# A change to a kernel

A Trainium2 kernel in raw Bass. Each change is traced through the code before it is run; then its result is given, and at the end why.

## The inputs

From the reference program:

~~~python
kernel_name = 'mk_perceiver_d2_seqx_r8_3d9806'
~~~

The reference program's inputs, by name, type and shape:

~~~text
x: float32 [32, 32, 128]
ctx_1024: float32 [32, 257, 128]
L0_attn_Wk: float32 [128, 128]
L0_attn_Wv: float32 [128, 128]
L0_attn_Wr: float32 [128, 128]
L0_attn_Wo: float32 [128, 128]
L0_attn_time_decay: float32 [128]
L0_attn_time_first: float32 [128]
L0_attn_time_mix_key: float32 [128]
L0_attn_time_mix_value: float32 [128]
L0_attn_time_mix_receptance: float32 [128]
L0_ffn_shared_up: float32 [512, 128]
L0_ffn_shared_gate: float32 [512, 128]
L0_ffn_shared_down: float32 [128, 512]
L0_ffn_routed_up: float32 [7, 512, 128]
L0_ffn_routed_gate: float32 [7, 512, 128]
L0_ffn_routed_down: float32 [7, 128, 512]
L0_ffn_router_w: float32 [7, 128]
L1_xattn_w1: float32 [128, 512]
L1_xattn_b1: float32 [512]
L1_xattn_w2: float32 [512, 128]
L1_xattn_b2: float32 [128]
L1_xattn_g1: float32 [128]
L1_xattn_beta1: float32 [128]
L1_xattn_g2: float32 [128]
L1_xattn_beta2: float32 [128]
L1_xattn_g3: float32 [128]
L1_xattn_beta3: float32 [128]
L1_attn_Wq: float32 [128, 128]
L1_attn_bq: float32 [128]
L1_attn_Wk: float32 [128, 128]
L1_attn_bk: float32 [128]
L1_attn_Wv: float32 [128, 128]
L1_attn_bv: float32 [128]
L1_attn_Wo: float32 [128, 128]
L1_attn_bo: float32 [128]
L1_attn_Whel: float32 [16, 64, 8]
L1_attn_bhel: float32 [16, 64]
L1_ffn_gate: float32 [128, 16]
L1_ffn_W1: float32 [16, 128, 256]
L1_ffn_b1: float32 [16, 256]
L1_ffn_W2: float32 [16, 256, 128]
L1_ffn_b2: float32 [16, 128]
~~~

## The kernel

This version passes the check below. Parts that the changes do not touch are left out, as marked.

~~~python
import math
from contextlib import ExitStack
import concourse.bass as bass
from concourse import mybir
F32 = mybir.dt.float32
F32R = mybir.dt.float32r
BF16 = mybir.dt.bfloat16
I32 = mybir.dt.int32
ALU = mybir.AluOpType
ACT = mybir.ActivationFunctionType
AX = mybir.AxisListType
P = 128
NSEQ, T, D = 32, 32, 128
NT = NSEQ * T // P
HT = NT // 2
HN = HT * P
SPT = P // T
SPH = SPT * HT
S = 257
EPS = 1e-5
NE0, FF0, TOP0 = 8, 512, 2
NE1, FF1, TOP1 = 16, 256, 3
FFD = 512
NH, HD, HP = 16, 8, 32
NEG = -1e38
LN2 = math.log(2.0)
QF = float(HD) ** 0.5 / HP
VECS = [("tmk", 1), ("tmv", 1), ("tmr", 1), ("td", 1), ("tf", 1), ("db1", FFD // P), ("bqE", 2), ("bkE", 2), ("bqD", 4), ("bkD", 4),
        ("b1m", NE1 * FF1 // P)]
MATS = [("Wk", D), ("Wv", D), ("Wr", D), ("Wo", D), ("router", NE0 - 1), ("dw1", FFD), ("dw2", FFD),
        ("WqE", D), ("WkE", D), ("WvT", D), ("WoT", D), ("Whel", NH // 2 * 2 * P), ("WqD", 4 * P), ("WkD", 4 * P),
        ("gate", NE1)]
ROWS = [("g1", D), ("be1", D), ("g2", D), ("be2", D), ("g3", D), ("be3", D), ("b2", D), ("bv", D), ("bo", D)]
CONSTS = [("ident", P), ("causal", P), ("seq4", SPT), ("slot4", SPT * HD), ("biaslo", 1), ("maskA", 1), ("maskB", 1),
          ("newseq", T), ("rev0", NE0 - 1), ("rev1", NE1), ("sel0", NE0 + 1), ("sel1", NE1)]
def offsets(table):
    at, out = 0, {}
    for name, width in table:
        out[name] = (at, width)
        at += width
    return out, at
VEC_AT, VEC_W = offsets(VECS)
MAT_AT, MAT_W = offsets(MATS)
ROW_AT, ROW_W = offsets(ROWS)
CON_AT, CON_W = offsets(CONSTS)
def build(nc, d):
    with ExitStack() as ctx:
        def sb(name, shape, dt=F32):
            return ctx.enter_context(nc.sbuf_tensor(name, shape, dt))
        def sem(name):
            return ctx.enter_context(nc.semaphore(name))
        turn = [ctx.enter_context(nc.psum_tensor(f"turn{k}", [P, 512], F32)) for k in range(2)]
        pair = [ctx.enter_context(nc.psum_tensor(f"pair{k}", [P, 2, 512], F32)) for k in range(3)]
# ... lines 54 to 63 left out
        X = sb("X", [P, NT, D])
        Y = sb("Y", [P, NT, D])
        Y2b = sb("Y2b", [P, NT * D + 8])
        Y2 = Y2b[:, 0:NT * D].rearrange("p (t h) -> p t h", t=NT)
        YT = sb("YT", [P, NT * P])
# ... lines 69 to 75 left out
        with nc.sbuf_tensor("arena", [P, NSEQ * (S + 2 * D)], F32) as arena:
# ... lines 77 to 95 left out
        def slot(k, n=1):
            return work[:, k * HN:(k + n) * HN]
        def vcol(name, k=0, n=1):
            return vec[:, VEC_AT[name][0] + k:VEC_AT[name][0] + k + n]
        def mcol(name, k=0, n=None):
            a, w = MAT_AT[name]
            return mat[:, a + k:a + k + (w if n is None else n)]
        def rcol(name):
            return row[:, ROW_AT[name][0]:ROW_AT[name][0] + D]
        def ccol(name):
            return con[:, CON_AT[name][0]:CON_AT[name][0] + CON_AT[name][1]]
        def half(buf, h):
            return buf[:, h * HT:(h + 1) * HT, :].rearrange("p t h -> p (t h)")
        def yt(h):
            return YT[:, h * HN:(h + 1) * HN]
        def blk(ap, i):
            return ap[:, i * P:(i + 1) * P]
        ident = ccol("ident")
        cprobs = lambda t: work[:, t * 260:t * 260 + S]
# ... lines 115 to 121 left out
        rw = lambda h: rexp(h, 0)
        xc = slot(0)
        act_out, prod = [slot(1), slot(2)], [slot(3), slot(4), slot(9), slot(10)]
        moe_copy = lambda h: slot(5 + h)
        g3f = work[0:3 * NE1, 7 * HN:9 * HN]
        sprob, spT, smask = (lambda h: slot(11 + h)), (lambda h: slot(13 + h)), (lambda h: slot(15 + h))
        hid = lambda h: slot(4 * h, 4)
        HEL = [(u // 4, u % 4) for u in range(8)]
        aslot = lambda k: arena[:, k * HN:(k + 1) * HN]
        rot = lambda n: aslot(n % 8)
        dot_q, dot_k = (lambda u: aslot(8 + u % 2)), (lambda u, k: aslot(10 + 2 * k + u % 2))
        rslot = lambda k: arena_r[:, k * HN:(k + 1) * HN]
        qe_h, qe_l = (lambda h, w: rslot(22 + 4 * h + 2 * w)), (lambda h, w: rslot(23 + 4 * h + 2 * w))
        sq = lambda m: slot(4 + 2 * (m % 2), 2)
        n2 = lambda m: slot(8 + m % 2)
        sx, ex, ets = (lambda u: slot(10 + u % 2)), (lambda u: slot(12 + u % 2)), (lambda u: slot(14 + u % 2))
        oT = lambda h: slot(16)
        hsum, hm = (lambda u: hstat[:, 16 * (u % 2):16 * (u % 2) + 16]), hstat[:, 32:48]
        vb_at = [Y2b[:, 0:HN], Y2b[:, HN:2 * HN], arena[:, 30 * HN:31 * HN], arena[:, 31 * HN:32 * HN],
                 wraw[:, 0:HN], wraw[:, HN:2 * HN], wraw[:, 2 * HN:3 * HN], slot(17)]
        vb = lambda t: vb_at[t]
        bias_at, ones = [ph[0], ph[1], pl[0]], pl[1]
        def hel_bias(k):
            r, c = (0, k) if k < 12 else (32, k - 12)
            return bias_at[c // 4][r:r + 2, (c % 4) * P:(c % 4 + 1) * P], ones[r:r + 2, :]
        def own_banks(rows):
            return pair[2][rows, :, :].rearrange("p j (i k t) -> p j i k t", i=2, k=2)[:, :, :, :, rows]
        def own_scores(u, p, rows):
            return sx(u)[rows, :].rearrange("p (i j k t) -> p j i k t", i=4, j=2, k=2)[:, :, 2 * p:2 * p + 2]
        def whel(parts, k):
            return parts[k // 12][:, (k % 12) * P:(k % 12 + 1) * P]
        def parts_of(w):
            return gpart[:, 0:NT * 3 * w].rearrange("p (t n) -> p t n", t=NT)
        x_loaded, con_loaded, par_loaded, zl_loaded = sem("x_loaded"), sem("con_loaded"), sem("par_loaded"), sem("zl_loaded")
        z_loaded = [sem(f"z_loaded{t}") for t in range(NT)]
        dve_step, act_step, pool_step = sem("dve_step"), sem("act_step"), sem("pool_step")
        const_ready = sem("const_ready")
        eps_ready, n_var, n_inv = sem("eps_ready"), sem("n_var"), sem("n_inv")
        tok_ready = sem("tok_ready")
        tr_done = sem("tr_done")
        feat_ready = sem("feat_ready")
        y_hi, y_lo = sem("y_hi"), sem("y_lo")
        c_scores, c_max, c_probs, c_last, c_ptr, c_pT, c_out, c_x = (
            sem("c_" + n) for n in ("scores", "max", "probs", "last", "ptr", "pT", "out", "x"))
        r_decay = sem("r_decay")
        r_ymix, r_mix, r_kvr, r_kv, r_er, r_max, r_arg, r_parg, r_exp, r_ev, r_rw, r_out = (
            sem("r_" + n) for n in ("ymix", "mix", "kvr", "kv", "er", "max", "arg", "parg", "exp", "ev", "rw", "out"))
        m_logits, m_shift, m_exp, m_parts, m_gT, m_g3 = (
            sem("m_" + n) for n in ("logits", "shift", "exp", "parts", "gT", "g3"))
        a_scores, a_masked, a_prob, a_out, a_y2 = (sem("a_" + n) for n in ("scores", "masked", "prob", "out", "y2"))
        f_h, f_relu, f_out, f_sum = (sem("f_" + n) for n in ("h", "relu", "out", "sum"))
        h_w, bias_loaded, h_bias = sem("h_w"), sem("bias_loaded"), sem("h_bias")
        h_e, h_eh, h_ec, h_hel, h_sq, h_n2, h_inv, h_norm, h_d, h_dq, h_dk, h_v, h_vb = (
            sem("h_" + n) for n in ("e", "eh", "ec", "hel", "sq", "n2", "inv", "norm", "d", "dq", "dk", "v", "vb"))
        h_s, h_sxa, h_sxd, h_sub, h_exp, h_sum, h_et, h_ets, h_pv, h_o, h_out, h_x = (
            sem("h_" + n) for n in ("s", "sxa", "sxd", "sub", "exp", "sum", "et", "ets", "pv", "o", "out", "x"))
        moe = [{n: sem(f"moe{k}_{n}") for n in (
            "wload", "whi", "wsplit", "gbc", "xcm", "xch", "xcp", "gate", "mm", "act", "mul", "hi", "prod", "down",
            "accdone", "copied", "back", "x")} for k in range(2)]
        stored = sem("stored")
        NF0, NF1 = FF0 // P, FF1 // P
        STEPS0 = [(k, h, f) for k in range(2) for h in range(2) for f in range(NF0)]
        STEPS1 = [(k, h, f) for k in range(4) for h in range(2) for f in range(NF1)]
        FREE0 = {"mul": 2, "prod": 4, "down": 2, "xcm": 2, "mm": 2 * NF0}
        FREE1 = {"mul": 2 * NF1, "prod": 4, "down": 4, "act": 4}
        WC = FF0
        WCH0, WCH1 = W0C // WC, W1C // WC
        ph4 = [b[:, 0:HN] for b in ph] + [b[:, W1C:W1C + HN] for b in wh]
        pl4 = [b[:, 0:HN] for b in pl] + [b[:, W1C:W1C + HN] for b in wl]
        def bodies(eng, n, body):
            with eng.Fori(0, n - 1) as i:
                body(i, False)
            body(n - 1, True)
        def own_wait(eng):
            eng.nop(nofuse=True)
        block = ctx.enter_context(nc.Block())
        @block.sync
        def _(sp):
# ... lines 200 to 210 left out
            for k, (w, cols, n) in enumerate(((d["w0"], W0C, NE0), (d["w1"], W1C, NE1 // 2))):
                m = moe[k]
                if k == 1:
                    sp.wait_ge(moe[0]["wsplit"], NE0 * WCH0)
                    sp.dma_start(wraw[0:34, :], d["hbias"]).then_inc(bias_loaded, 16)
                    sp.wait_ge(h_pv, len(HEL))
                sp.dma_start(wraw[:, 0:cols], w[0]).then_inc(m["wload"], 16)
# ... lines 218 to 222 left out
            for h in range(2):
                sp.wait_ge(moe[1]["x"], h + 1)
                sp.dma_start(ov[:, h * HT:(h + 1) * HT, :], X[:, h * HT:(h + 1) * HT, :]).then_inc(stored, 16)
            sp.wait_ge(stored, 32)
        @block.tensor
        def _(pe):
            turns = [0]
            def turn4(src):
                n = turns[0]
                turns[0] += 1
                pe.wait_ge(tok_ready, n + 1)
                if n >= 2:
                    pe.wait_ge(feat_ready, n - 1)
                for i in range(HT):
                    last = pe.transpose(blk(bank[n % 2], i), src(i), ident)
                last.then_inc(tr_done, 1)
                return n + 1
            def mm3(out, ah, al, bh, bl, start, stop):
                pe.matmul(out, ah, bh, start=start, stop=False)
                pe.matmul(out, ah, bl, start=False, stop=False)
                return pe.matmul(out, al, bh, start=False, stop=stop)
            def cross(call):
                def scores(t):
                    u = NT * call + t
                    pe.wait_ge(z_loaded[t], 32)
                    if u >= 2:
                        pe.wait_ge(c_last, u - 1)
                    for j in range(SPT):
                        b = SPT * t + j
                        last = pe.matmul(bank[2 + u % 2][T * j:T * j + T, 0:S], YT[:, b * T:(b + 1) * T], zT[:, b, :],
                                         start=True, stop=True)
                    last.then_inc(c_scores, 1)
                def turn_probs(t):
                    u = NT * call + t
                    pe.wait_ge(c_last, u + 1)
                    if u >= 2:
                        pe.wait_ge(c_pT, u - 1)
                    b = bank[4 + u % 2]
                    for c in range(2):
                        pe.transpose(blk(b, c), blk(cprobs(t), c), ident)
                    pe.transpose(b[0:SPT, 2 * P:3 * P], clast(t), ident).then_inc(c_ptr, 1)
                def weigh(t):
                    u = NT * call + t
                    pe.wait_ge(c_pT, u + 1)
                    if u >= 2:
                        pe.wait_ge(c_x, u - 1)
                    o = bank[6 + u % 2]
                    pe.matmul(o[:, 0:D], clastT(t), zlast[:, t, :], start=True, stop=False, skip_group_check=True)
                    for j in range(SPT):
                        for c in range(2):
                            last = pe.matmul(o[T * j:T * j + T, 0:D], cpT(t)[:, c * P + T * j:c * P + T * j + T],
                                             z[:, SPT * t + j, c, :], start=False, stop=c == 1, skip_group_check=True)
                    last.then_inc(c_out, 1)
                scores(0)
                scores(1)
                for t in range(NT + 1):
                    if t < NT:
                        turn_probs(t)
                    if t + 2 < NT:
                        scores(t + 2)
                    if t >= 1:
                        weigh(t - 1)
            def route(name, ne, rows, call):
                for t in range(NT):
                    last = pe.matmul(bank[2][:, t * NE1:t * NE1 + ne], blk(YT, t), mcol(name), start=True, stop=True)
                last.then_inc(m_logits, 1)
                for h in range(2):
                    pe.wait_ge(m_parts, call + 1)
                    for i in range(HT):
                        last = pe.transpose(blk(bank[3 + h].bitcast(BF16), i)[0:rows, :],
                                            parts_of(rows // 3)[:, h * HT + i, :], identb[:, :])
                    last.then_inc(m_gT, 1)
            def close(acc, rows, m):
                for h in range(2):
                    last = pe.matmul(acc[h], zerob[0:rows, :], g3b[0:rows, h * HN:(h + 1) * HN], start=False, stop=True)
                last.then_inc(m["accdone"], 1)
            def turn_back(m):
                for h in range(2):
                    pe.wait_ge(m["copied"], h + 1)
                    for i in range(HT):
                        last = pe.transpose(blk(bank[2 + h], i), blk(moe_copy(h), i), ident)
                    last.then_inc(m["back"], 1)
            acc = [bank[6], bank[7]]
            def moe0():
                m = moe[0]
                ROWS = 3 * NE0
                def spread(expert, un, g):
                    h = un % 2
                    pe.wait_ge(m["xcm"], g + FREE0["xcm"] - 1)
                    own_wait(pe)
                    pe.matmul(bank[h], selb[0:ROWS, bass.ds(expert, 1)].to_broadcast([ROWS, P]),
                              g3b[0:ROWS, h * HN:(h + 1) * HN], start=True, stop=True).then_inc(m["gbc"], 1)
                def up(i, q, last=False):
                    k, h, f = STEPS0[q % len(STEPS0)]
                    expert = 2 * i + q // (2 * NF0)
# ... lines 318 to 330 left out
                def down(i, q):
                    k, h, f = STEPS0[q]
                    pe.wait_ge(m["prod"], len(STEPS0) * i + q + 1 + FREE0["prod"])
                    c = slice(2 * FF0 + f * P, 2 * FF0 + (f + 1) * P)
                    mm3(acc[h], wh[k][:, c], wl[k][:, c], ph[q % 2][:, :], pl[q % 2][:, :], False, False)\
                        .then_inc(m["down"], 1)
# ... lines 337 to 345 left out
                def body(i, last):
                    for q in range(len(STEPS0)):
                        if not last or q + 2 < len(STEPS0):
                            up(i, q + 2, last)
                        down(i, q)
# ... lines 351 to 353 left out
            def moe1():
# ... lines 355 to 360 left out
                def up(i, q):
# ... lines 362 to 364 left out
                    if f == 0:
# ... lines 366 to 369 left out
                        pe.matmul(bank[h], selb[:, bass.ds(expert + (NE0 + 1), 1)].to_broadcast([3 * NE1, P]),
                                  g3b[:, cols], start=True, stop=True).then_inc(m["gbc"], 1)
                    pe.wait_ge(m["act"], base + q - 3 + FREE1["act"])
                    a = slice((k % 2) * 2 * FF1 + f * P, (k % 2) * 2 * FF1 + (f + 1) * P)
                    mm3(bank[2 + q % 4], wh[k // 2][:, a], wl[k // 2][:, a], yTh[:, cols], yTl[:, cols], True, True)\
                        .then_inc(m["mm"], 1)
                def down(i, q):
                    k, h, f = STEPS1[q]
                    pe.wait_ge(m["prod"], len(STEPS1) * i + q + 1 + FREE1["prod"])
                    c = slice((k % 2) * 2 * FF1 + FF1 + f * P, (k % 2) * 2 * FF1 + FF1 + (f + 1) * P)
                    mm3(acc[h], wh[k // 2][:, c], wl[k // 2][:, c], ph4[q % 4], pl4[q % 4], False, False)\
                        .then_inc(m["down"], 1)
                for q in range(3):
                    up(0, q)
                def body(i, last):
                    for q in range(len(STEPS1)):
                        if not last or q + 3 < len(STEPS1):
                            up(i, q + 3)
                        down(i, q)
# ... lines 389 to 398 left out
            for h in range(2):
# ... lines 400 to 402 left out
                for g, name in enumerate(("Wk", "Wv", "Wr")):
                    pe.wait_ge(r_mix, 3 * h + g + 1)
                    last = pe.matmul(bank[2 + 3 * h + g], mcol(name), rmix(h, g), start=True, stop=True)
                last.then_inc(r_kvr, 1)
            for h in range(2):
                pe.wait_ge(r_rw, h + 1)
                for i in range(HT):
                    last = pe.matmul(blk(bank[2 + h], i), blk(rw(h), i), mcol("Wo"), start=True, stop=True)
                last.then_inc(r_out, 1)
            for h in range(2):
# ... lines 413 to 416 left out
            for h in range(2):
                n = turn4(lambda i: Y[:, h * HT + i, :])
                pe.wait_ge(feat_ready, n)
                for i in range(HT):
                    y = blk(yt(h), i)
                    last = pe.matmul(blk(bank[2 + h], i), y, y, start=True, stop=True)
                last.then_inc(a_scores, 1)
            for h in range(2):
                n = turn4(lambda i: blk(sprob(h), i))
                pe.wait_ge(feat_ready, n)
                for i in range(HT):
                    last = pe.matmul(blk(bank[6 + h], i), blk(spT(h), i), Y[:, h * HT + i, :], start=True, stop=True)
                last.then_inc(a_out, 1)
            for h in range(2):
# ... lines 431 to 434 left out
            for h in range(2):
# ... lines 436 to 439 left out
                for f in range(FFD // P):
                    u = h * (FFD // P) + f
                    if u >= 2:
                        pe.wait_ge(f_relu, u - 1)
                    pe.matmul(bank[2 + u % 2], blk(mcol("dw1"), f), yt(h), start=True, stop=True).then_inc(f_h, 1)
                pe.wait_ge(f_relu, (h + 1) * (FFD // P))
                for i in range(HT):
                    for f in range(FFD // P):
                        last = pe.matmul(blk(bank[4 + h], i), blk(hid(h), f * HT + i), blk(mcol("dw2"), f),
                                         start=f == 0, stop=f == FFD // P - 1)
                last.then_inc(f_out, 1)
            def project(h):
                parity = yt(h).rearrange("p (m c) -> p c m", c=2)
                if h == 1:
                    pe.wait_ge(h_ec, 2)
                    pe.wait_ge(h_vb, HT)
                for w, name in enumerate(("WqE", "WkE")):
                    for g in range(2):
                        for c in range(2):
                            last = pe.matmul(bank[6 + w][64 * c:64 * c + 64, g * 256:(g + 1) * 256],
                                             mcol(name, g * 64, 64), parity[:, c, :], start=True, stop=True)
                    last.then_inc(h_e, 1)
            def dots(u, w):
# ... lines 463 to 468 left out
                        pe.wait_ge(h_ets, u - 2)
                    if u >= 2:
                        pe.wait_ge(h_vb, min(HT + u - 1, NT))
                    if u == 7:
                        pe.wait_ge(feat_ready, 17)
                else:
                    if u >= 3:
                        pe.wait_ge(h_o, u - 2)
                    if u == 7:
                        pe.wait_ge(h_x, 1)
                    if u == 1:
                        pe.wait_ge(feat_ready, 16)
                mm3(bank[w], blk(xch[w], g), blk(xcl[w], g), yTh[:, cols], yTl[:, cols], True, True).then_inc(h_d, 1)
            def rotate(u, w, j):
                h, g = HEL[u]
                n, pr = 4 * u + 2 * w + j, 2 * g + j
                if n == 3:
                    pe.wait_ge(f_sum, 2)
                if n >= 4:
                    pe.wait_ge(h_norm, n - 3)
                cols = slice((pr // 4) * 256, (pr // 4 + 1) * 256)
                for c in range(2):
                    bias, one = hel_bias(2 * pr + c)
                    o = bank[2 + n % 4][:, c * 256:(c + 1) * 256]
                    pe.matmul(o, bias, one[:, 0:256], start=True, stop=False)
                    last = mm3(o, whel(wh, 2 * pr + c), whel(wl, 2 * pr + c), qe_h(h, w)[:, cols], qe_l(h, w)[:, cols],
                               False, True)
                last.then_inc(h_hel, 1)
            def score(u, p):
                if p == 0:
                    pe.wait_ge(h_norm, 4 * u + 4)
                    pe.wait_ge(h_dq, u + 1)
                    pe.wait_ge(h_dk, u + 1)
                if 2 * u + p >= 1:
                    pe.wait_ge(h_sxa, 2 * u + p)
                    pe.wait_ge(h_sxd, 2 * u + p)
                for i in range(2):
                    cols = slice((2 * p + i) * P, (2 * p + i + 1) * P)
                    for k in range(2):
                        for n, (a, b) in enumerate(((rot(4 * u + k), rot(4 * u + 2 + k)), (dot_q(u), dot_k(u, k)))):
                            for j in range(2):
                                rows = slice(64 * j, 64 * j + 64)
                                last = pe.matmul(pair[2][:, j, (2 * i + k) * P:(2 * i + k + 1) * P], a[rows, cols],
                                                 b[rows, cols], start=n == 0, stop=n == 1, skip_group_check=True)
                last.then_inc(h_s, 1)
            def turn_weights(u):
                pe.wait_ge(h_exp, u + 1)
                pe.wait_ge(h_dq, min(u + 3, 8))
                if u >= 1:
                    pe.wait_ge(h_ets, u)
                if u == 5:
                    pe.wait_ge(feat_ready, 17)
                for i in range(HT):
                    last = pe.transpose(blk(bank[0], i), blk(ex(u), i), ident)
                last.then_inc(h_et, 1)
            def weigh_values(u):
                h, g = HEL[u]
                pe.wait_ge(h_ets, u + 1)
                pe.wait_ge(h_vb, HT * (h + 1))
                pe.wait_ge(h_dk, min(u + 3, 8))
                if u >= 1:
                    pe.wait_ge(h_o, u)
                if u == 5:
                    pe.wait_ge(h_x, 1)
                for i in range(HT):
                    last = pe.matmul(blk(bank[1], i), blk(ets(u), i), blk(vb(h * HT + i), g), start=True, stop=True)
                last.then_inc(h_pv, 1)
            def values(t, b):
                by_slot = mcol("WvT").rearrange("p (g s x) -> p s g x", g=4, s=4)
                for s in range(4):
                    for j in range(SPT):
                        c = (t * SPT + j) * T
                        last = pe.matmul(b[32 * s:32 * s + 32, 32 * j:32 * j + 32], YT[:, c:c + T], by_slot[:, s],
                                         start=True, stop=True)
                last.then_inc(h_v, 1)
            def turn_results(h):
                pe.wait_ge(h_ets, 4 * h + 4 + (h == 0))
                turn4(lambda i: Y[:, h * HT + i, :])
            def project_out(h):
                pe.wait_ge(h_o, 4 * h + 4 + (h == 0))
                pe.wait_ge(feat_ready, 17 + 2 * h)
                for i in range(HT):
                    last = pe.matmul(blk(bank[1], i), blk(oT(h), i), mcol("WoT"), start=True, stop=True)
                last.then_inc(h_out, 1)
            def prepare(h):
                if h == 1:
                    pe.wait_ge(h_dk, 1)
                n = turn4(lambda i: Y[:, h * HT + i, :])
                pe.wait_ge(feat_ready, n)
                project(h)
            prepare(0)
            pe.wait_ge(h_w, 1)
            pe.wait_ge(h_bias, 1)
            for u in range(len(HEL) + 2):
                if u % 4 == 0 and u < len(HEL):
# ... lines 564 to 607 left out
        def _(act):
            count = {"turn": 0, "step": 0, "norm": 0}
            def step(ins):
                count["step"] += 1
                ins.then_inc(act_step, 1)
                act.wait_ge(act_step, count["step"])
            def copy_turned(dst):
                n = count["turn"]
                count["turn"] += 1
                act.wait_ge(tr_done, n + 1)
                act.activation(dst, bank[n % 2], ACT.Copy).then_inc(feat_ready, 1)
            def inverse_std(*halves):
                hs = slice(halves[0] * HT, (halves[-1] + 1) * HT)
                count["norm"] += 1
                act.wait_ge(n_var, count["norm"])
                step(act.activation(ry[:, hs], mv[:, hs, 1], ACT.Ln, bias=eps[:, :]))
                act.activation(ry[:, hs], ry[:, hs], ACT.Exp, scale=-0.5).then_inc(n_inv, 1)
            def round_turned(h):
                act.wait_ge(feat_ready, count["turn"])
                c = slice(h * HN, (h + 1) * HN)
                act.activation(yTh[:, c], YT[:, c], ACT.Copy).then_inc(y_hi, 1)
            scale = float(D) ** -0.5
            LN_EXP = "natural_log_exp_and_others"
# ... lines 631 to 665 left out
            def weights_hi(m, load, k, c, free):
                act.wait_ge(m["wload"], 16 * load + 16)
                if free is not None:
                    act.wait_ge(m["down"], free)
                cols = slice(c * WC, (c + 1) * WC)
                act.activation(wh[k][:, cols], wraw[:, cols], ACT.Copy).then_inc(m["whi"], 1)
# ... lines 672 to 695 left out
            bodies(act, NE0 // 2, body0)
            act.wait_ge(m["accdone"], 1)
            for h in range(2):
                act.activation(moe_copy(h), bank[6 + h], ACT.Copy).then_inc(m["copied"], 1)
# ... lines 700 to 720 left out
            for h in range(2):
                copy_turned(yt(h))
                for f in range(FFD // P):
                    u = h * (FFD // P) + f
                    act.wait_ge(f_h, u + 1)
                    act.activation(hid(h)[:, f * HN:(f + 1) * HN], bank[2 + u % 2], ACT.Relu,
                                   bias=vcol("db1", f)).then_inc(f_relu, 1)
            def squares(m):
                if m >= 2:
                    act.wait_ge(h_n2, m - 1)
                for j in range(2):
                    n = 2 * m + j
                    act.wait_ge(h_hel, n + 1)
                    act.activation(sq(m)[:, j * HN:(j + 1) * HN], bank[2 + n % 4], ACT.Square).then_inc(h_sq, 1)
            def inverse(m):
                act.wait_ge(h_n2, m + 1)
                step(act.activation(n2(m), n2(m), ACT.Ln, scale=float(2 ** 20), bias=lntiny[:, :]))
                act.activation(n2(m), n2(m), ACT.Exp, scale=-0.5, bias=(cq, ck)[m % 2][:, :]).then_inc(h_inv, 1)
            def extract(u, p):
                act.wait_ge(h_s, 2 * u + p + 1)
                if u >= 2:
                    act.wait_ge(h_exp, u - 1)
                for j in (2, 3):
                    rows = slice(T * j, T * j + T)
                    last = act.activation(own_scores(u, p, rows), own_banks(rows), ACT.Copy)
                last.then_inc(h_sxa, 1)
            def prepare(h):
                copy_turned(yt(h))
                for w, name in enumerate(("bqE", "bkE")):
                    act.wait_ge(h_e, 2 * h + w + 1)
                    for g in range(2):
                        c = slice(g * 256, (g + 1) * 256)
                        last = act.activation(qe_h(h, w)[:, c], bank[6 + w][:, c], ACT.Identity, bias=vcol(name, g))
                    last.then_inc(h_eh, 1)
                round_turned(h)
# ... lines 756 to 760 left out
            for u in range(len(HEL) + 2):
                if u < len(HEL):
                    act.wait_ge(h_d, 2 * u + 1)
                    if u >= 2:
                        act.wait_ge(h_s, 2 * u - 2)
                    act.activation(dot_q(u), bank[0], ACT.Identity, bias=vcol("bqD", u % 4)).then_inc(h_dq, 1)
                if u >= 2:
                    act.wait_ge(h_sub, u - 1)
# ... lines 769 to 800 left out
            act.activation(gq[:, :, 0:NE1], gq[:, :, 0:NE1], ACT.Exp).then_inc(m_exp, 1)
            m = moe[1]
            act.sem_inc(m["act"], FREE1["act"])
            def relu(i, q):
                base = len(STEPS1) * i
                m = moe[1]
                act.wait_ge(m["mm"], base + q + 1)
                act.wait_ge(m["mul"], base + q - 1 + FREE1["mul"])
                own_wait(act)
                k, h, f = STEPS1[q % len(STEPS1)]
                at = 4 * NF1 * i + (VEC_AT["b1m"][0] + q // (2 * NF1) * NF1 + f)
                act.activation(act_out[q % 2], bank[2 + q % 4], ACT.Relu, bias=vec[:, bass.ds(at, 1)])\
                    .then_inc(m["act"], 1)
            def body1(i, last):
                m, base = moe[1], len(STEPS1) * i
                for q in range(len(STEPS1)):
                    act.wait_ge(m["mul"], base + q + 1 + FREE1["mul"])
                    act.wait_ge(m["down"], base + q - 3 + FREE1["down"])
                    act.activation(ph4[q % 4], prod[q % 4], ACT.Copy).then_inc(m["hi"], 1)
                    if not last or q + 2 < len(STEPS1):
                        relu(i, q + 2)
            relu(0, 0)
            relu(0, 1)
            bodies(act, NE1 // 4, body1)
            act.wait_ge(m["accdone"], 1)
            for h in range(2):
                act.activation(moe_copy(h), bank[6 + h], ACT.Copy).then_inc(m["copied"], 1)
        @block.gpsimd
        def _(pool):
# ... lines 830 to 836 left out
            pool.tensor_copy(selb[:, :], con[0:3 * NE1, CON_AT["sel0"][0]:CON_AT["sel1"][0] + CON_AT["sel1"][1]])\
                .then_inc(pool_step, 1)
            pool.wait_ge(pool_step, 1)
            pool.wait_ge(par_loaded, 4 * 16)
            pool.sem_inc(const_ready, 1)
# ... lines 842 to 846 left out
                pool.wait_ge(r_arg, 3 * h + 3)
                pool.tensor_tensor(rmix(h, 0), rexp(h, 1), rmix(h, 1), ALU.mult).then_inc(r_ev, 1)
                pool.wait_ge(r_exp, 4 * h + 4)
                pool.wait_ge(r_ev, 2 * h + 1)
                pool.tensor_tensor(rmix(h, 1), rexp(h, 3), rmix(h, 1), ALU.mult).then_inc(r_ev, 1)
            def y_rest(h, n):
                pool.wait_ge(y_hi, n)
                c = slice(h * HN, (h + 1) * HN)
                pool.tensor_tensor(yTl[:, c], YT[:, c], yTh[:, c].bitcast(F32), ALU.subtract).then_inc(y_lo, 1)
            def weights_lo(m, nch, load, k):
                for c in range(nch):
                    cols = slice(c * WC, (c + 1) * WC)
                    pool.wait_ge(m["whi"], nch * load + c + 1)
                    pool.tensor_tensor(wl[k][:, cols], wraw[:, cols], wh[k][:, cols].bitcast(F32), ALU.subtract)\
                        .then_inc(m["wsplit"], 1)
            def pool_body0(i, last):
                weights_lo(moe[0], WCH0, 2 * i + 1, 1)
                if not last:
                    weights_lo(moe[0], WCH0, 2 * i + 2, 0)
            for h in range(2):
                y_rest(h, h + 1)
            weights_lo(moe[0], WCH0, 0, 0)
            bodies(pool, NE0 // 2, pool_body0)
            pool.wait_ge(moe[0]["accdone"], 1)
            pool.memset(ones[0:34, :].bitcast(F32), 1.0)
            parts = [(wh[0][:, :], wl[0][:, :], mcol("Whel", 0, W0C)),
                     (wh[1][:, 0:HN], wl[1][:, 0:HN], mcol("Whel", W0C, HN)),
                     (xch[0][:, :], xcl[0][:, :], mcol("WqD")), (xch[1][:, :], xcl[1][:, :], mcol("WkD"))]
            for hi, lo, w in parts:
                pool.tensor_copy(hi, w).then_inc(pool_step, 1)
            pool.wait_ge(pool_step, 5)
            for hi, lo, w in parts:
                last = pool.tensor_tensor(lo, w, hi.bitcast(F32), ALU.subtract)
            last.then_inc(h_w, 1)
            def add_squares(m):
                pool.wait_ge(h_sq, 2 * m + 2)
                if m >= 2:
                    pool.wait_ge(h_norm, 2 * m - 2)
                s4 = sq(m).rearrange("p (j c m) -> p j c m", j=2, c=2)
                pool.tensor_tensor(n2(m).rearrange("p (j m) -> p j m", j=2), s4[:, :, 0], s4[:, :, 1], ALU.add)\
                    .then_inc(h_n2, 1)
            y_rest(0, 3)
            for m in range(2 * len(HEL)):
                add_squares(m)
                if m == 1:
                    y_rest(1, 4)
            def split_pair(load, k, free):
                m = moe[1]
                pool.wait_ge(m["wload"], 16 * load + 16)
                if free is not None:
                    pool.wait_ge(m["down"], free)
                for c in range(WCH1):
                    cols = slice(c * WC, (c + 1) * WC)
                    own_wait(pool)
                    pool.tensor_copy(wh[k][:, cols], wraw[:, cols]).then_inc(m["whi"], 1)
# ... lines 902 to 906 left out
            def pool_body1(i, last):
                split_pair(2 * i + 1, 1, 4 * NF1 * (2 * i) + FREE1["down"])
                if not last:
                    split_pair(2 * i + 2, 0, 4 * NF1 * (2 * i + 1) + FREE1["down"])
# ... lines 911 to 915 left out
        def _(dve):
            count = {"step": 0, "norm": 0}
            def step(ins):
                count["step"] += 1
                ins.then_inc(dve_step, 1)
                dve.wait_ge(dve_step, count["step"])
            def layernorm(halves, src, dst, after=None):
                ts = range(halves[0] * HT, (halves[-1] + 1) * HT)
                hs = slice(ts[0], ts[-1] + 1)
                for t in ts:
                    last = dve.bn_stats(st[:, t, :], src[:, t, :])
                step(last)
                for t in ts:
                    last = dve.bn_aggr(mv[:, t, :], st[:, t, :])
                count["norm"] += 1
                last.then_inc(n_var, 1)
                dve.wait_ge(n_var, count["norm"])
                v, r, w = ve[:, hs], ry[:, hs], rt[:, hs]
                step(dve.tensor_scalar(v, mv[:, hs, 1], EPS, None, ALU.add))
                dve.wait_ge(n_inv, count["norm"])
                step(dve.tensor_tensor(w, r, r, ALU.mult))
                step(dve.scalar_tensor_tensor(w, w, -0.5, v, ALU.mult, ALU.mult))
                step(dve.scalar_tensor_tensor(r, w, 1.5, r, ALU.add, ALU.mult))
                for h in halves:
                    for t in range(h * HT, (h + 1) * HT):
                        last = dve.tensor_scalar(dst[:, t, :], src[:, t, :], mv[:, t, 0:1], ry[:, t:t + 1],
                                                 ALU.subtract, ALU.mult)
                    if after is None:
                        last.then_inc(tok_ready, 1)
                    else:
                        step(last)
                        after(h)
            def along(name):
                return rcol(name).rearrange("p (a h) -> p a h", a=1).to_broadcast([P, HT, D])
            def affine(h, buf, g, b):
                v = buf[:, h * HT:(h + 1) * HT, :]
                step(dve.tensor_tensor(v, v, along(g), ALU.mult))
                return dve.tensor_tensor(v, v, along(b), ALU.add)
            def cross(call):
                def top(t):
                    dve.wait_ge(c_scores, NT * call + t + 1)
                    step(dve.tensor_reduce(nmx[:, t:t + 1], bank[2 + t % 2][:, 0:S], AX.X, ALU.max))
                    dve.tensor_scalar(nmx[:, t:t + 1], nmx[:, t:t + 1], -float(D) ** -0.5, None, ALU.mult)\
                        .then_inc(c_max, 1)
                def result(t):
                    dve.wait_ge(c_out, NT * call + t + 1)
                    o = bank[6 + t % 2]
                    if call == 0:
                        dve.tensor_tensor(X[:, t, :], o[:, 0:D], X[:, t, :], ALU.add).then_inc(c_x, 1)
                    else:
                        dve.scalar_tensor_tensor(Y2[:, t, :], o[:, 0:D], ssum[:, t:t + 1], Y2[:, t, :],
                                                 ALU.mult, ALU.add).then_inc(c_x, 1)
                if call == 1:
                    top(0)
                    top(1)
                for t in range(NT + 2):
                    if t < NT:
                        u = NT * call + t
                        dve.wait_ge(c_probs, u + 1)
                        dve.tensor_scalar(clast(t), ccol("seq4"), cprobs(t)[:, S - 1:S], None, ALU.mult)\
                            .then_inc(c_last, 1)
                        if call == 1:
                            step(dve.reciprocal(ssum[:, t:t + 1], ssum[:, t:t + 1]))
                        dve.wait_ge(c_ptr, u + 1)
                        b = bank[4 + u % 2]
                        dve.tensor_copy(clastT(t), b[0:SPT, 2 * P:3 * P])
                        dve.tensor_copy(cpT(t), b[:, 0:2 * P]).then_inc(c_pT, 1)
                    if t >= 2:
                        result(t - 2)
                    if call == 1 and t + 2 < NT:
                        top(t + 2)
                dve.wait_ge(c_x, (call + 1) * NT)
            def over_experts(v, ne):
                return v[:, :].rearrange("p (t a) -> p t a", a=1).to_broadcast([P, NT, ne])
            def softmax_router(ne, r0, call):
                dve.wait_ge(m_logits, call + 1)
                lg = bank[2][:, 0:NT * NE1].rearrange("p (t e) -> p t e", e=NE1)[:, :, 0:ne]
                step(dve.tensor_reduce(gs1[:, :], lg, AX.X, ALU.max))
                dve.tensor_tensor(gq[:, :, 0:ne], lg, over_experts(gs1, ne), ALU.subtract).then_inc(m_shift, 1)
                dve.wait_ge(m_exp, call + 1)
                step(dve.tensor_reduce(gs1[:, :], gq[:, :, 0:ne], AX.X, ALU.add))
                step(dve.reciprocal(gs1[:, :], gs1[:, :]))
                step(dve.tensor_tensor(gp[:, :, r0:r0 + ne], gq[:, :, 0:ne], over_experts(gs1, ne), ALU.mult))
# ... lines 999 to 1026 left out
            def moe_end(m):
                for h in range(2):
                    dve.wait_ge(m["back"], h + 1)
                    dve.tensor_tensor(half(X, h), bank[2 + h], half(X, h), ALU.add).then_inc(m["x"], 1)
# ... lines 1031 to 1052 left out
            for h in range(2):
                dve.wait_ge(r_kv, h + 1)
                K = rmix(h, 0)
# ... lines 1056 to 1094 left out
            routing_parts(NE0, 0)
            m = moe[0]
            dve.sem_inc(m["mul"], FREE0["mul"])
            dve.sem_inc(m["prod"], FREE0["prod"])
            dve.sem_inc(m["xcm"], FREE0["xcm"])
            def scale_input(un, g):
                dve.wait_ge(m["gbc"], g + 1)
                dve.tensor_tensor(xc, bank[un % 2], yt(un % 2), ALU.mult).then_inc(m["xcm"], 1)
            def input_lo(un, g):
                dve.wait_ge(m["xch"], g + 1)
                dve.tensor_tensor(xcl[un % 2][:, :], xc, xch[un % 2][:, :].bitcast(F32), ALU.subtract)\
                    .then_inc(m["xcp"], 1)
            scale_input(0, 0)
            input_lo(0, 0)
            def gated(i, q):
                base = len(STEPS0) * i
                dve.wait_ge(m["act"], base + q + 1)
                dve.wait_ge(m["mm"], base + q + 1 + FREE0["mm"])
                dve.wait_ge(m["prod"], base + q - 3 + FREE0["prod"])
                dve.tensor_tensor(prod[q % 4], act_out[q % 2], bank[4 + q % 2], ALU.mult).then_inc(m["mul"], 1)
            def next_input(i, q, last):
                f, un = q % NF0, q // NF0 + 1
                if last and un >= 4 or f > 1:
                    return
                if f == 0:
                    dve.wait_ge(m["xcp"], 4 * i + un)
                    scale_input(un, 4 * i + un)
                else:
                    input_lo(un, 4 * i + un)
            def body0(i, last):
                for q in range(len(STEPS0)):
                    if not last or q + 1 < len(STEPS0):
                        gated(i, q + 1)
                    dve.wait_ge(m["hi"], len(STEPS0) * i + q + 1)
                    dve.tensor_tensor(pl[q % 2][:, :], prod[q % 4], ph[q % 2][:, :].bitcast(F32), ALU.subtract)\
                        .then_inc(m["prod"], 1)
                    if not last or q + 1 < len(STEPS0):
                        next_input(i, q + 1, last)
            gated(0, 0)
            next_input(0, 0, False)
            bodies(dve, NE0 // 2, body0)
            moe_end(m)
# ... lines 1137 to 1140 left out
                s3 = smask(h).rearrange("p (t k) -> p t k", t=HT)
                causal = ccol("causal").rearrange("p (a k) -> p a k", a=1).to_broadcast([P, HT, P])
                dve.wait_ge(a_scores, h + 1)
                step(dve.tensor_tensor(s3, bank[2 + h].rearrange("p (t k) -> p t k", t=HT), causal, ALU.add))
                step(dve.tensor_reduce(nmx[:, hs], s3, AX.X, ALU.max))
                dve.tensor_scalar(nmx[:, hs], nmx[:, hs], -float(D) ** -0.5, None, ALU.mult).then_inc(a_masked, 1)
            for h in range(2):
                hs = slice(h * HT, (h + 1) * HT)
                dve.wait_ge(a_prob, h + 1)
                dve.sem_inc(tok_ready, 1)
                step(dve.reciprocal(ssum[:, hs], ssum[:, hs]))
            for h in range(2):
                dve.wait_ge(a_out, h + 1)
                for i in range(HT):
                    t = h * HT + i
                    last = dve.scalar_tensor_tensor(Y2[:, t, :], blk(bank[6 + h], i), ssum[:, t:t + 1], Y[:, t, :],
                                                    ALU.mult, ALU.add)
                last.then_inc(a_y2, 1)
            dve.wait_ge(a_y2, 2)
            layernorm((0, 1), Y2, Y2, lambda h: affine(h, Y2, "g1", "be1").then_inc(tok_ready, 1))
            dve.wait_ge(tok_ready, 12)
            cross(1)
            layernorm((0, 1), Y2, Y2, lambda h: affine(h, Y2, "g2", "be2").then_inc(tok_ready, 1))
            dve.wait_ge(bias_loaded, 16)
            dve.wait_ge(moe[0]["accdone"], 1)
            for c, b in enumerate(bias_at):
                raw = wraw[0:34, c * HN:(c + 1) * HN]
                step(dve.tensor_copy(b[0:34, :], raw))
                last = dve.scalar_tensor_tensor(b[0:34, :], b[0:34, :].bitcast(F32), ccol("biaslo")[0:34, :], raw,
                                                ALU.mult, ALU.add)
            last.then_inc(h_bias, 1)
            def finish_decoder(h):
                dve.wait_ge(tok_ready, 13 + h)
                dve.wait_ge(tr_done, 13 + h)
                v = Y2[:, h * HT:(h + 1) * HT, :]
                step(dve.tensor_tensor(v, v, along("b2"), ALU.add))
                dve.wait_ge(f_out, h + 1)
                dve.tensor_tensor(half(Y2, h), bank[4 + h], half(Y2, h), ALU.add).then_inc(f_sum, 1)
                dve.wait_ge(f_sum, h + 1)
                layernorm((h,), Y2, Y2, lambda h: step(affine(h, Y2, "g3", "be3")))
                step(dve.tensor_tensor(half(X, h), half(Y2, h), half(X, h), ALU.add))
                layernorm((h,), X, Y)
            def split_qk(h):
                for w, name in enumerate(("bqE", "bkE")):
                    dve.wait_ge(h_eh, 2 * h + w + 1)
                    for g in range(2):
                        c = slice(g * 256, (g + 1) * 256)
                        last = dve.scalar_tensor_tensor(qe_l(h, w)[:, c], bank[6 + w][:, c], vcol(name, g),
                                                        qe_h(h, w)[:, c].bitcast(F32), ALU.add, ALU.subtract)
                    last.then_inc(h_ec, 1)
# ... lines 1191 to 1193 left out
            def mask_dot(u):
                dve.wait_ge(h_d, 2 * u + 2)
                if u >= 2:
                    dve.wait_ge(h_s, 2 * u - 2)
                bias = vcol("bkD", u % 4)
                dve.tensor_scalar(dot_k(u, 0), bank[1], bias, ccol("maskA"), ALU.add, ALU.mult)
                dve.tensor_scalar(dot_k(u, 1), bank[1], bias, ccol("maskB"), ALU.add, ALU.mult).then_inc(h_dk, 1)
            def extract(u, p):
                dve.wait_ge(h_s, 2 * u + p + 1)
                if u >= 2:
                    dve.wait_ge(h_exp, u - 1)
                for j in (0, 1):
                    rows = slice(T * j, T * j + T)
                    last = dve.tensor_copy(own_scores(u, p, rows), own_banks(rows))
                last.then_inc(h_sxd, 1)
            def normalise(m):
                dve.wait_ge(h_inv, m + 1)
                if m >= 4:
                    dve.wait_ge(h_s, 2 * (m // 2) - 2)
                for j in range(2):
                    n = 2 * m + j
                    inv = n2(m)[:, j * 256:(j + 1) * 256].rearrange("p (b s) -> p b s", s=T // 2)
                    for c in range(2):
                        out = rot(n).rearrange("p (b c s) -> p c b s", c=2, s=T // 2)[:, c]
                        src = bank[2 + n % 4][:, c * 256:(c + 1) * 256].rearrange("p (b s) -> p b s", s=T // 2)
                        last = dve.scalar_tensor_tensor(out, inv, (QF, 1.0)[m % 2] * 1e12, src, ALU.min, ALU.mult)
                    last.then_inc(h_norm, 1)
            def value_blocks(t, b):
                dve.wait_ge(h_v, t + 1)
                keep = ccol("slot4").rearrange("p (a s x) -> p a s x", a=1, s=4).to_broadcast([P, 4, 4, HD])
                for j in range(SPT):
                    v = b[:, 32 * j:32 * j + 32].rearrange("p (g a x) -> p g a x", g=4, a=1).to_broadcast([P, 4, 4, HD])
                    last = dve.tensor_tensor(vb(t).rearrange("p (g b s x) -> p b g s x", g=4, b=4, s=4)[:, j], v, keep,
                                             ALU.mult)
                last.then_inc(h_vb, 1)
            def softmax_shift(u):
                dve.wait_ge(h_sxd, 2 * u + 2)
                dve.wait_ge(h_sxa, 2 * u + 2)
                s3 = sx(u).rearrange("p (g t) -> p g t", t=T)
                step(dve.tensor_reduce(hm, s3, AX.X, ALU.max))
                top = hm.rearrange("p (g a) -> p g a", a=1).to_broadcast([P, NH, T])
                dve.tensor_tensor(s3, s3, top, ALU.subtract).then_inc(h_sub, 1)
            def softmax_sum(u):
                dve.wait_ge(h_exp, u + 1)
                r = hsum(u)
                step(dve.tensor_reduce(r, ex(u).rearrange("p (g t) -> p g t", t=T), AX.X, ALU.add))
                dve.reciprocal(r, r).then_inc(h_sum, 1)
# ... lines 1241 to 1257 left out
            def add_out(h):
                dve.wait_ge(h_out, h + 1)
                dve.tensor_tensor(half(X, h), bank[1], half(X, h), ALU.add).then_inc(h_x, 1)
            dve.wait_ge(h_bias, 1)
            for u in range(len(HEL) + 2):
                if u == 0:
# ... lines 1264 to 1301 left out
            def weigh(i, q):
                base = len(STEPS1) * i
                k, h, f = STEPS1[q % len(STEPS1)]
                dve.wait_ge(m["act"], base + q + 1 + FREE1["act"])
                if f == 0:
                    dve.wait_ge(m["gbc"], 8 * i + q // NF1 + 1)
                dve.wait_ge(m["prod"], base + q - 3 + FREE1["prod"])
                dve.tensor_tensor(prod[q % 4], act_out[q % 2], bank[h], ALU.mult).then_inc(m["mul"], 1)
            def body1(i, last):
                for q in range(len(STEPS1)):
                    if not last or q + 1 < len(STEPS1):
                        weigh(i, q + 1)
                    dve.wait_ge(m["hi"], len(STEPS1) * i + q + 1)
                    dve.tensor_tensor(pl4[q % 4], prod[q % 4], ph4[q % 4].bitcast(F32), ALU.subtract)\
                        .then_inc(m["prod"], 1)
# ... lines 1317 to 1319 left out
def kernel(**inputs):
# ... lines 1321 to 1325 left out
    def columns(v, n):
        return v.reshape(n, P).T
    def chunks(m):
        return m.reshape(-1, P, m.shape[1]).transpose(1, 0, 2).reshape(P, -1)
# ... lines 1330 to 1332 left out
    def strips(m):
        out = np.zeros((m.shape[1], 4, 4, T), f32)
        for g in range(4):
            for r, s in strip_of.items():
                out[:, g, s, 0:HD] = m[(4 * g + r) * HD:(4 * g + r + 1) * HD].T
        return out.reshape(m.shape[1], 4 * P)
# ... lines 1339 to 1353 left out
    def parity_bias(b):
        return np.concatenate([b.reshape(2, 64).T] * 2, 0)
# ... lines 1356 to 1370 left out
    same = tok[:, None] // T == tok[None, :] // T
# ... lines 1372 to 1385 left out
    def pack(table, parts):
        for name, width in table:
            assert parts[name].shape[1] == width, (name, parts[name].shape)
        return np.concatenate([np.asarray(parts[name], f32) for name, _ in table], 1)
# ... lines 1390 to 1408 left out
    args = {k: nc.dram_tensor(f"in_{k}", v.shape, F32, kind="ExternalInput").ap() for k, v in arrays.items()}
    args["out"] = nc.dram_tensor("out_x", (NT * P, D), F32, kind="ExternalOutput").ap()
# ... lines 1411 to 1414 left out
~~~

## The check

Each version is built for the chip and then run in the instruction-level simulator with its race detector on. The run must end, and the outputs must be finite and agree with the reference within bounds. A version can fail by a data race, a semaphore race, a deadlock, NaN or inf, wrong values, a read of memory that it has not written, or a refusal by the build. The simulator fills memory that was never written with NaN and refuses most reads of bytes that still belong to an earlier tile.

## Change 1, to the kernel above

~~~diff
--- before.py
+++ after.py
@@ -143,7 +143,7 @@
         bias_at, ones = [ph[0], ph[1], pl[0]], pl[1]
         def hel_bias(k):
             r, c = (0, k) if k < 12 else (32, k - 12)
-            return bias_at[c // 4][r:r + 2, (c % 4) * P:(c % 4 + 1) * P], ones[r:r + 2, :]
+            return blk(bias_at[c // 4], c % 4), ones[:, 8 * r:8 * r + 256]
         def own_banks(rows):
             return pair[2][rows, :, :].rearrange("p j (i k t) -> p j i k t", i=2, k=2)[:, :, :, :, rows]
         def own_scores(u, p, rows):
@@ -170,7 +170,7 @@
             sem("m_" + n) for n in ("logits", "shift", "exp", "parts", "gT", "g3"))
         a_scores, a_masked, a_prob, a_out, a_y2 = (sem("a_" + n) for n in ("scores", "masked", "prob", "out", "y2"))
         f_h, f_relu, f_out, f_sum = (sem("f_" + n) for n in ("h", "relu", "out", "sum"))
-        h_w, bias_loaded, h_bias = sem("h_w"), sem("bias_loaded"), sem("h_bias")
+        h_w, bias_loaded, h_bias, bias_zero = sem("h_w"), sem("bias_loaded"), sem("h_bias"), sem("bias_zero")
         h_e, h_eh, h_ec, h_hel, h_sq, h_n2, h_inv, h_norm, h_d, h_dq, h_dk, h_v, h_vb = (
             sem("h_" + n) for n in ("e", "eh", "ec", "hel", "sq", "n2", "inv", "norm", "d", "dq", "dk", "v", "vb"))
         h_s, h_sxa, h_sxd, h_sub, h_exp, h_sum, h_et, h_ets, h_pv, h_o, h_out, h_x = (
@@ -490,7 +490,7 @@
                 for c in range(2):
                     bias, one = hel_bias(2 * pr + c)
                     o = bank[2 + n % 4][:, c * 256:(c + 1) * 256]
-                    pe.matmul(o, bias, one[:, 0:256], start=True, stop=False)
+                    pe.matmul(o, bias, one, start=True, stop=False)
                     last = mm3(o, whel(wh, 2 * pr + c), whel(wl, 2 * pr + c), qe_h(h, w)[:, cols], qe_l(h, w)[:, cols],
                                False, True)
                 last.then_inc(h_hel, 1)
@@ -868,13 +868,19 @@
             weights_lo(moe[0], WCH0, 0, 0)
             bodies(pool, NE0 // 2, pool_body0)
             pool.wait_ge(moe[0]["accdone"], 1)
-            pool.memset(ones[0:34, :].bitcast(F32), 1.0)
+            for b in bias_at:
+                pool.memset(b[:, :].bitcast(F32), 0.0)
+            pool.memset(ones[:, :].bitcast(F32), 0.0).then_inc(pool_step, 1)
+            pool.wait_ge(pool_step, 2)
+            for r in (0, 32):
+                pool.memset(ones[r:r + 2, 8 * r:8 * r + 256].bitcast(F32), 1.0).then_inc(bias_zero, 1)
+            pool.wait_ge(bias_zero, 2)
             parts = [(wh[0][:, :], wl[0][:, :], mcol("Whel", 0, W0C)),
                      (wh[1][:, 0:HN], wl[1][:, 0:HN], mcol("Whel", W0C, HN)),
                      (xch[0][:, :], xcl[0][:, :], mcol("WqD")), (xch[1][:, :], xcl[1][:, :], mcol("WkD"))]
             for hi, lo, w in parts:
                 pool.tensor_copy(hi, w).then_inc(pool_step, 1)
-            pool.wait_ge(pool_step, 5)
+            pool.wait_ge(pool_step, 6)
             for hi, lo, w in parts:
                 last = pool.tensor_tensor(lo, w, hi.bitcast(F32), ALU.subtract)
             last.then_inc(h_w, 1)
@@ -1162,7 +1168,7 @@
             cross(1)
             layernorm((0, 1), Y2, Y2, lambda h: affine(h, Y2, "g2", "be2").then_inc(tok_ready, 1))
             dve.wait_ge(bias_loaded, 16)
-            dve.wait_ge(moe[0]["accdone"], 1)
+            dve.wait_ge(bias_zero, 2)
             for c, b in enumerate(bias_at):
                 raw = wraw[0:34, c * HN:(c + 1) * HN]
                 step(dve.tensor_copy(b[0:34, :], raw))
~~~

### Trace

1. The hunks in order.
- `hel_bias`: the stationary operand becomes all 128 partitions of one P-wide block of `bias_at[c // 4]`; the moving operand becomes `ones[:, 8*r:8*r+256]`, all partitions.
- A new semaphore `bias_zero`.
- `rotate`: the bias matmul into `bank[2 + n % 4]` takes `one` whole.
- Pool: zero memsets of `ph[0]`, `ph[1]`, `pl[0]`, `pl[1]`; one more `pool_step` increment; two 1.0 memsets incrementing `bias_zero`; the later wait goes from 5 to 6.
- DVE: the wait on `moe[0]["accdone"]` becomes `bias_zero >= 2`.

2. Shapes. NT = 8, HT = 4, HN = 512. `blk(ph[0], c % 4)` is `[128, 128]`, columns up to 512. For r = 0 `ones` gives columns 0..256, for r = 32 columns 256..512. The passing code slices `b[:, 0:HN]` from `ph + pl`, so each is at least 512 wide. The output `o` is `[128, 256]`, half a bank. K = 128 on both operands, both starting at partition 0. The shapes agree.

3. Does the product still equal the bias? `pr = 2g + j` runs 0..7, so k = 2pr + c runs 0..15.
- k = 0: r = 0, block 0 of `ph[0]`. `ones[:, 0:256]` holds 1.0 in rows 0, 1 and zero elsewhere, including rows 32, 33, whose ones lie in columns 256..512. The result is row 0 + row 1.
- k = 11: r = 0, c = 11, `pl[0]` block 3, the same selection.
- k = 12: r = 32, c = 0, `ph[0]` block 0 against `ones[:, 256:512]`, 1.0 in rows 32, 33 only.
- k = 15: c = 3, `ph[0]` block 3, rows 32, 33.
Each selects the rows that the old `[r:r + 2]` slice selected.

4. Are the newly read rows finite and written? Zero times NaN would spread. Rows 34..127 come from `pool.memset(b[:, :].bitcast(F32), 0.0)`. Rows 2..31 are written by the DVE: `tensor_copy(b[0:34, :], raw)` from `wraw[0:34, :]`, loaded from `d["hbias"]`, then `b * biaslo + raw`. These rows were computed before the change too, from host arrays. The lines building `hbias` and `biaslo` in `kernel` are left out. The simulator's NaN fill does not reach them, since both are loaded from inputs over all 34 rows.

5. Semaphore counts. `pool_step`: 1 after `selb`, 2 after the `ones` zeroing, then four copies give 6, matching `pool.wait_ge(pool_step, 6)`. The wait for 2 is issued before any of the four copies, so only the `ones` memset can meet it. The passing constant 5 = 1 + 4 confirms that no hidden increment comes earlier. `bias_zero` gets exactly two increments and both waiters ask for 2, the full count. Later `pool_step` waits, if any, would lie in left-out lines; the printed part of `split_pair` uses `m["whi"]`. No cycle forms: after its moe0 loop Pool waits only on `accdone` and itself before raising `bias_zero`.

6. The dropped DVE wait. `bias_zero` follows `pool.wait_ge(moe[0]["accdone"], 1)`, so the DVE write into `ph`, `pl` still follows the moe0 reads by TensorE. The DVE has also passed `moe_end(m)`, which waits on `back`.

7. Pool memsets against earlier users of `ph`, `pl`. In moe0 the DVE writes `pl[q % 2]` and reads `ph[q % 2]`, incrementing `prod`; TensorE waits on `prod` in `down`, then `close` raises `accdone` on a later matmul. The Trainium skill's "PSUM — Partial Sum Buffer" states that matmuls start and complete in program order. The call of `close` for moe0 is left out; the old `ones` memset into `pl[1]` and the old DVE write into `bias_at` both rested on this wait for the same four buffers, and the printed chain prod → down → accdone covers them.

8. Are the three bias memsets ordered before the DVE write of rows 0..33? They carry no increment. The chain is: memsets of `bias_at`, memset of `ones` with `pool_step`, wait, two memsets with `bias_zero`. The question is whether completion of the `ones` memset implies completion of the three before it. The Trainium skill's "GPSIMD Engine Reference" says an instruction completes when all eight cores are done, and that each core starts the next instruction after finishing its share of the previous one, with no barrier between cores. The `ones[:, :]` memset covers all 128 partitions, so every core takes part and has finished its share of the three earlier memsets. Its increment therefore covers them, and `pool.wait_ge(pool_step, 2)` carries that to `bias_zero`.

9. `ones` written twice. Zero then 1.0 on rows 0..1 and 32..33 are separated by `pool.wait_ge(pool_step, 2)`. The two 1.0 memsets are disjoint. They start at partitions 0 and 32 with two partitions each. TensorE reads `ones` after `pe.wait_ge(h_w, 1)`, raised after `pool.wait_ge(bias_zero, 2)`, and reads the bias blocks after `pe.wait_ge(h_bias, 1)`. `h_bias` sits on the last DVE write; the earlier ones are followed by `step` waits.

10. Operand legality. The `.bitcast(F32)` on `ph`, `pl` indicates F32R buffers; the declarations are left out. Rows 34..127 of the stationary operand now come from a memset through an F32 view, and the moving operand likewise. The values 0.0 and 1.0 are exact, so no rounding question changes them. Whether the builder checks the producer of a float32r operand, the Trainium skill does not say; the identical form, a Pool memset via `bitcast(F32)` feeding this matmul, is accepted by the same builder for `ones`. All memset targets are SBUF, legal for Pool.

11. PSUM bits. The bias matmul has `start=True` on `[128, 256]`, clearing the whole bank's bits. For c = 0 it and `mm3` finish columns 0..256 before c = 1 starts; c = 1 clears bits but leaves data, and nothing accumulates on the first half again. Output partitions and flags are unchanged by the diff. The matmul now uses the full array like `mm3`, so no second row tile writes the bank.

12. Later users. moe1 rewrites `ph4`, `pl4` after its own chain, which follows all `rotate` matmuls through TensorE order: `hi` follows `mul`, which follows `act`, `mm` and so a later matmul. The wider reads finish before then.

13. Weighing. No certain fault was found: counts agree, selection matches, all read rows have writers. The riskiest new access is the DVE write of rows 0..33 over the Pool zero memsets that carry no increment of their own; `pool.wait_ge(pool_step, 2)` followed by `dve.wait_ge(bias_zero, 2)` closes it. Lesser risks are a builder objection to the F32-view fill and non-finite padding in `hbias`. The version is expected to pass.

Verdict before the run: it passes the check (chance of passing: 82 in 100).

### Result

The version passed the check. It also gave the right result on a Trainium2 chip.

## Why change 1 passed

A near version failed with a data race:

~~~text
RaceCondition: Serialization hazard (Pool instruction with Q7 core 0 writing SBUF partitions 32-47 then Pool instruction with Q7 core 2 writing SBUF partitions 32-47): the earlier instruction is Pool instruction #50 and engine Pool is only synchronized with Pool instructions through #48 when the current instruction issues; two Q7 cores both reading, or both writing, the same 16 SBUF partitions at the same time can corrupt data and hang the Pool engine (seen on trn2 hardware). Make the Pool engine wait for the earlier instruction's completion before it issues the current one.
Earlier instruction:
[cut]
~~~

From that version to this one:

~~~diff
--- before.py
+++ after.py
@@ -874,6 +874,6 @@
             pool.wait_ge(pool_step, 2)
             for r in (0, 32):
-                last = pool.memset(ones[r:r + 2, 8 * r:8 * r + 256].bitcast(F32), 1.0)
-            last.then_inc(bias_zero, 1)
+                pool.memset(ones[r:r + 2, 8 * r:8 * r + 256].bitcast(F32), 1.0).then_inc(bias_zero, 1)
+            pool.wait_ge(bias_zero, 2)
             parts = [(wh[0][:, :], wl[0][:, :], mcol("Whel", 0, W0C)),
                      (wh[1][:, 0:HN], wl[1][:, 0:HN], mcol("Whel", W0C, HN)),
@@ -1169,5 +1169,5 @@
             layernorm((0, 1), Y2, Y2, lambda h: affine(h, Y2, "g2", "be2").then_inc(tok_ready, 1))
             dve.wait_ge(bias_loaded, 16)
-            dve.wait_ge(bias_zero, 1)
+            dve.wait_ge(bias_zero, 2)
             for c, b in enumerate(bias_at):
                 raw = wraw[0:34, c * HN:(c + 1) * HN]
~~~

The weakest place is the pair of `pool.memset(ones[r:r + 2, 8 * r:8 * r + 256].bitcast(F32), 1.0)` and the Pool instruction after them.

The rule comes from the message: two Q7 cores must not write the same 16 partitions at once, even on different bytes. Cores are counted from the operand's start partition. The r = 32 memset starts at partition 32, so core 0 writes the group 32-47. The next instruction, `pool.tensor_copy(hi, w)` into `wh[0][:, :]`, starts at 0, so core 2 writes 32-47. The Trainium skill's "GPSIMD Engine Reference" states that consecutive Pool instructions are no barrier between cores.

In the near version nothing stood between them. The message has #50 on core 0 and Pool synchronized only through #48, which fits `pool.wait_ge(pool_step, 2)` on the zeroing of `ones`, then two memsets; the later instruction is likely the first copy. `pool.wait_ge(bias_zero, 2)` closes it: both memsets increment, and Pool waits for both before the copies. The same holds on entry, where `pool.wait_ge(pool_step, 2)` separates core 2's zeroing from core 0's memset. The old `ones[0:34, :]` memset started at 0, so the cores matched. The DVE wait rises to `dve.wait_ge(bias_zero, 2)`, the new full count. Its writes of rows 0..33 go to `bias_at`, not to `ones`, so what they must follow is the zeroing of `bias_at`; the reported hazard lies between two Pool instructions. A version with that DVE wait alone: not run.

The trace in hindsight. Steps 5 and 9 carried the result: the counts 1, 2, 6 and 2 are right, and both Pool waits were quoted. But step 9 treated the memsets by bytes ("disjoint") and used `pool.wait_ge(bias_zero, 2)` only to order TensorE's read; the core hazard against the following `tensor_copy` was never raised, and step 13 ranked another access as riskiest. Steps 2, 4, 7 and 10 rested on left-out lines: the widths of `ph` and `pl`, `hbias` and `biaslo`, the call of `close`, the guessed F32R dtype. The simulator and chip runs settle the two open doubts: the builder accepts the F32-view fill, and the padding rows are finite.

To carry over. When a change adds a Pool instruction whose operand starts at a partition other than 0, count its Q7 cores from that start and compare them with the Pool instructions before and after it; where different cores both write, or both read, the same 16 partitions, a wait that covers the earlier one's completion or an explicit drain must stand between them, even for different tensors.
